# A change to a kernel

A Trainium2 kernel in raw Bass. Each change is traced through the code before it is run; then its result is given, and at the end why.

## The inputs

From the reference program:

~~~python
kernel_name = 'mk_gnn_ffn_d1_gnn_r8_29a998'
~~~

The reference program's inputs, by name, type and shape:

~~~text
x: float32 [6250, 512]
src: int32 [100000]
dst: int32 [100000]
edge_attr_20: float32 [100000, 20]
edge_attr_3: float32 [100000, 3]
edge_weight: float32 [100000]
L0_gnn_W_in2f_s: float32 [128, 128]
L0_gnn_W_in2f_v: float32 [128, 128]
L0_gnn_Wf1: float32 [20, 128]
L0_gnn_bf1: float32 [128]
L0_gnn_Wf2: float32 [128, 768]
L0_gnn_bf2: float32 [768]
L0_gnn_W1_s: float32 [256, 128]
L0_gnn_W1_v: float32 [256, 128]
L0_gnn_W2_s: float32 [128, 128]
L0_gnn_W2_v: float32 [128, 128]
L0_ffn_Wa: float32 [3, 160, 160]
L0_ffn_ba: float32 [3, 160]
L0_ffn_Ws: float32 [3, 160, 160]
L0_ffn_bs: float32 [3, 160]
~~~

## The kernel

This version passes the check below. Parts that the changes do not touch are left out, as marked.

~~~python
from contextlib import ExitStack
import numpy as np
import concourse.bass as bass
from concourse import mybir
F32 = mybir.dt.float32
BF16 = mybir.dt.bfloat16
F16 = mybir.dt.float16
I32 = mybir.dt.int32
ALU = mybir.AluOpType
ACT = mybir.ActivationFunctionType
AX = mybir.AxisListType
N = 6250
E = 100000
C = 128
D = 4 * C
NRBF = 20
P = 125
TPG = 4
GE = TPG * P
NG = E // GE
NT = N // P
WIN = 48
MAXP = (N + WIN - 1) // WIN
NP = N + WIN
# ... lines 25 to 32 left out
LOWS = 1 << LOW_BITS
HIGHS = ((N - 1) >> (BUCKET_BITS + LOW_BITS)) + 1
SRC, RCUT, UNIT, DST = C, C + 1, C + 2, C + 5
ROW = C + 6
class Steps:
    def __init__(self, sem, ahead=0):
        self.sem, self.ahead = sem, ahead
    def start(self, eng):
        if self.ahead:
            eng.sem_inc(self.sem, self.ahead)
    def wait(self, eng, step):
        eng.wait_ge(self.sem, step + 1 + self.ahead)
    def wait_apart(self, eng, step, passed):
        self.wait(eng, step)
        eng.sem_inc(passed, 1)
class Item:
    def __init__(self, g, it, slot, use, total):
        self.g, self.it, self.slot, self.use, self.total = g, it, slot, use, total
        self.first = isinstance(g, int) and g == 0
        self.fresh = isinstance(g, int) and g < 4
    def later(self, n):
        if isinstance(self.g, int) and self.g + n >= self.total:
# ... lines 55 to 60 stand in the diff
    for s in range(lead):
        body(item(k, 0, s, total))
    turns = (total - lead - reach) // 4
    with eng.Fori(0, turns) as i:
        for s in range(4):
            body(item(k, i, s + lead, total))
    for s in range(total - lead - 4 * turns):
        body(item(k, turns, s + lead, total))
def alloc(nc, ctx):
    def sb(name, shape, dt=F32):
        return ctx.enter_context(nc.sbuf_tensor(name, shape, dt))
    def ps(name, shape, dt=F32):
        return ctx.enter_context(nc.psum_tensor(name, shape, dt))
    def sem(name):
        return ctx.enter_context(nc.semaphore(name))
    return sb, ps, sem
def setup_and_nodes(nc, a, keep):
    with ExitStack() as ctx:
        sb, ps, sem = alloc(nc, ctx)
# ... lines 80 to 103 left out
        ident = keep["ident"]
# ... lines 105 to 108 left out
        s_w = sem("s_w")
# ... lines 110 to 134 left out
        def _(sp):
# ... lines 136 to 143 left out
            def load(tile):
                nxt = tile.later(4)
                if nxt:
                    normed.wait(sp, tile.it)
                    sp.dma_start(x_t[:, tile.slot, :], a["x"][bass.ds(nxt.g * P, P), :]).then_inc(s_x[tile.slot], 16)
            over(sp, 0, NT, 4, load)
        @block.gpsimd
        def _(pool):
            pool.memset(ident[:, :], 0.0).then_inc(s_id, 1)
# ... lines 153 to 155 left out
            pool.iota(keep["win_iota_int"][:, :], pattern=[[1, WIN]], base=0, channel_multiplier=0).then_inc(s_win, 1)
# ... lines 157 to 162 left out
            pool.iota(keep["row_iota_int"][:, :], pattern=[[1, C]], base=0, channel_multiplier=0).then_inc(s_win, 1)
            pool.iota(keep["part_iota_int"][:, :], pattern=[[0, 1]], base=0, channel_multiplier=1).then_inc(s_win, 1)
            pool.iota(keep["ends_iota_int"][:, :, :], pattern=[[GE - 1, 2], [GE, NG]], base=0, channel_multiplier=0).then_inc(s_win, 1)
# ... lines 166 to 180 left out
            pool.tensor_tensor(rsq[:, 0, :], rsq[:, 0, :], rsq[:, 1, :], ALU.add).then_inc(s_sq, 1)
            pool.wait_ge(s_sq, 2)
            pool.tensor_tensor(rsq[:, 0, :], rsq[:, 0, :], rsq[:, 2, :], ALU.add).then_inc(s_sq, 1)
            pool.wait_ge(s_ready, 32)
        @block.scalar
        def _(act):
            act.dma_start(wf2_raw[:, :], a["Wf2"][:, 0:D]).then_inc(s_w, 16)
            act.dma_start(bf2_raw[:, :], a["bf2"][:, 0:D].to_broadcast([P, D])).then_inc(s_w, 16)
            act.dma_start(w1_raw[:, 0:2, :], a["W1_s"].rearrange("(f h) c -> f h c", h=2)).then_inc(s_w, 16)
            act.dma_start(w1_raw[:, 2:4, :], a["W1_v"].rearrange("(f h) c -> f h c", h=2)).then_inc(s_w, 16)
            act.dma_start(w2_raw[:, 0, :], a["W2_s"]).then_inc(s_w, 16)
            act.dma_start(w2_raw[:, 1, :], a["W2_v"]).then_inc(s_w, 16)
            copied.start(act)
            for s in range(4):
                act.sem_inc(s_rows_out[s], 16)
            act.wait_ge(s_w_in, 32)
            nc.scalar.mul(w_in_s[:, :, :], w_in[:, :, :], RC).then_inc(s_setup, 1)
            act.wait_ge(s_w, 16 * 6)
# ... lines 199 to 204 left out
            def roots(tile):
                var.wait(act, tile.it)
                nc.scalar.activation(std[:, tile.slot:tile.slot + 1], mv[:, tile.slot, 1:2], ACT.Sqrt,
                                     bias=eps[:, 0:1]).then_inc(root.sem, 1)
            def body(tile):
# ... lines 210 to 214 left out
                act.dma_start(a["table"][bass.ds(tile.g * P, P), :], rows[:, tile.slot, :]).then_inc(s_rows_out[tile.slot], 16)
            def copy(tile):
                turned.wait(act, tile.it)
                projected.wait(act, tile.it - 4)
                nc.scalar.copy(xT[:, tile.slot, :, :], psT[tile.slot][:, :, :]).then_inc(copied.sem, 1)
# ... lines 220 to 228 left out
        def _(pe):
# ... lines 230 to 233 left out
            def turn(tile):
                normed.wait(pe, tile.it)
                copied.wait(pe, tile.it - 4)
                for b in range(4):
                    part = xn[:, tile.slot, 0:C] if b == 0 else xn[:, tile.slot, C + b - 1:C + b - 1 + 3 * C - 2:3]
                    last = nc.tensor.transpose(psT[tile.slot][:, b, :], part, ident[0:P, 0:P])
                last.then_inc(turned.sem, 1)
            def body(tile):
# ... lines 242 to 245 left out
                for b in range(4):
                    last = nc.tensor.matmul(psR[tile.slot][:, b, :], xT[:, tile.slot, b, :],
                                            w_in_s[:, min(b, 1), :], start=True, stop=True)
                last.then_inc(projected.sem, 1)
# ... lines 250 to 252 left out
        def _(dve):
            chain = [0]
            def link(ins):
                chain[0] += 1
                ins.then_inc(s_v, 1)
# ... lines 258 to 269 left out
            def moments(tile):
                dve.wait_ge(s_x[tile.slot], tile.use * 16 + 16)
# ... lines 272 to 282 left out
            def body(tile):
# ... lines 284 to 288 left out
                dve.wait_ge(s_rows_out[tile.slot], tile.use * 16 + 16)
# ... lines 290 to 306 left out
def count_edges(nc, a, keep):
    with ExitStack() as ctx:
        sb, ps, sem = alloc(nc, ctx)
# ... lines 310 to 348 left out
        def _(pe):
            counted.start(pe)
            def count(gr):
                hot_made.wait(pe, gr.it)
                stored.wait(pe, gr.it - 4)
                for t in range(TPG):
                    last = nc.tensor.matmul(ps_c[gr.slot][:, t * LOWS:(t + 1) * LOWS], high_hot[gr.slot][:, t, :],
                                            low4[gr.slot][:, t, :], start=True, stop=True)
                last.then_inc(counted.sem, 1)
# ... lines 358 to 364 left out
        def _(dve):
            chain = [0]
            def link(ins):
                chain[0] += 1
                ins.then_inc(s_v, 1)
# ... lines 370 to 394 left out
            nc.vector.tensor_reduce(row_total[:, :], total[:, :], AX.X, ALU.add).then_inc(s_row, 1)
# ... lines 396 to 400 left out
            for j in range(LOWS):
                ins = nc.vector.scalar_tensor_tensor(out=ended[:, :, :], in0=keep["ends_iota"][0:HIGHS, :, :], scalar=end[:, j:j + 1],
# ... lines 403 to 405 left out
            ins.then_inc(s_ended, 1)
# ... lines 407 to 414 left out
            nc.vector.tensor_scalar(keep["base"][:, :], ps_base[0:1, 0:NG], float(BUCKET), None, ALU.mult)
# ... lines 416 to 422 left out
def place_edges(nc, a, keep):
    with ExitStack() as ctx:
        sb, ps, sem = alloc(nc, ctx)
        fT = [sb(f"fT{s}", [NRBF + 1, GE]) for s in range(4)]
# ... lines 427 to 459 left out
        def _(sp):
            sp.wait_ge(s_ones, 1)
            def load(gr):
                spread_out.wait(sp, gr.it - 4)
                sp.dma_start(fT[gr.slot][0:NRBF, :], a["edge_attr_20"][:, bass.ds(gr.g * GE, GE)]).then_inc(s_f[gr.slot], 16)
# ... lines 465 to 476 left out
        def _(act):
            hidden_read.start(act)
            nc.scalar.preload_act_table_set("natural_log_exp_and_others")
            def body(gr):
# ... lines 481 to 484 left out
                if not gr.fresh:
                    act.wait_ge(s_out[gr.slot], gr.use * 64)
                nc.scalar.activation(rows[gr.slot][:, :, 0:C], ps_h[c][:, :, :], ACT.Relu).then_inc(hidden_read.sem, 1)
# ... lines 488 to 490 left out
                nc.scalar.activation(b[:, :, :], b[:, :, :], ACT.Ln, scale=0.5, bias=keep["half"][0:P, 0:1]).then_inc(log_made.sem, 1)
            over(act, 0, NG, 2, body, lead=4)
        @block.tensor
        def _(pe):
            spread_out.start(pe)
            looked.start(pe)
            def spread(gr):
                pe.wait_ge(s_f[gr.slot], gr.use * 16 + 16)
# ... lines 499 to 505 left out
                for i, out in enumerate((ps_key[gr.slot % 2], ps_high[gr.slot % 2])):
                    for t in range(TPG):
                        last = nc.tensor.matmul(out[:, t * P:(t + 1) * P], keys4[gr.slot][:, t, i:i + 1].to_broadcast([P, C]),
                                                keep["ident16"][0:P, 0:P], start=True, stop=True)
                last.then_inc(spread_out.sem, 1)
            def look_up(gr):
                high_made.wait(pe, gr.it)
                picked_made.wait(pe, gr.it - 1)
                for t in range(TPG):
                    last = nc.tensor.matmul(ps_look[:, t * LOWS:(t + 1) * LOWS], high_T[gr.slot % 2][:, t * P:(t + 1) * P],
                                            keep["places"][:, :, bass.ds(gr.g * TPG + t, 1)].rearrange("p l a -> p (l a)"),
                                            start=True, stop=True)
                last.then_inc(looked.sem, 1)
# ... lines 519 to 525 left out
        def _(dve):
            for st in (keys_made, high_made, ranked, picked_made, row_made):
                st.start(dve)
            for s in range(4):
                ins = nc.vector.memset(fT[s][:, :], 1.0)
            ins.then_inc(s_ones, 1)
            def keys(gr):
                spread_out.wait(dve, gr.it - 4)
                nc.vector.tensor_copy(keyf[gr.slot][:, :], keep["keys"][:, bass.ds(gr.g * TPG, TPG), 0]).then_inc(keyf_made.sem, 1)
                nc.vector.tensor_copy(keys4[gr.slot][:, :, :], keep["keys"][:, bass.ds(gr.g * TPG, TPG), :]).then_inc(keys_made.sem, 1)
            def from_psum(gr):
# ... lines 537 to 543 left out
                for t in range(TPG):
                    ins = nc.vector.scalar_tensor_tensor(out=same[c][:, t, :], in0=ps_key[c][0:P, t * P:(t + 1) * P],
                                                         scalar=keyf[gr.slot][:, t:t + 1], in1=keep["earlier"][0:P, 0:P],
                                                         op0=ALU.is_equal, op1=ALU.mult, accum_out=rank[c][:, t:t + 1])
                ins.then_inc(ranked.sem, 1)
            def to_row(gr):
                c = gr.slot % 2
                looked.wait(dve, gr.it)
                nc.vector.tensor_tensor(picked[c][:, :, :], ps_look[:, 0:TPG * LOWS].rearrange("p (t l) -> p t l", l=LOWS),
                                        keep["low_hot"][:, bass.ds(gr.g * TPG, TPG), :], ALU.mult).then_inc(picked_made.sem, 1)
                picked_made.wait(dve, gr.it)
                nc.vector.tensor_reduce(first_of[c][:, :], picked[c][:, :, :], AX.X, ALU.add).then_inc(first_made.sem, 1)
                log_made.wait(dve, gr.it)
                r = rows[gr.slot]
                nc.vector.tensor_tensor(r[:, :, 0:C], r[:, :, 0:C], size[c][:, :, :], ALU.add)
                nc.vector.tensor_copy(r[:, :, C:ROW], keep["edge"][:, bass.ds(gr.g * TPG, TPG), :])
                ranked.wait(dve, gr.it)
                first_made.wait(dve, gr.it)
                nc.vector.tensor_tensor(place[gr.slot][:, :], first_of[c][:, :], rank[c][:, :], ALU.add).then_inc(row_made.sem, 1)
            keys(item(0, 0, 0, NG))
            keys(item(0, 0, 1, NG))
            from_psum(item(0, 0, 0, NG))
# ... lines 566 to 572 left out
def sum_edges(nc, a, keep):
    with ExitStack() as ctx:
        sb, ps, sem = alloc(nc, ctx)
# ... lines 576 to 580 left out
        cut = [sb(f"cut{s}", [P, TPG, 4]) for s in range(2)]
        eq = sb("eq", [P, TPG, WIN])
        vu = sb("vu", [P, TPG, 3, C])
        dot2 = sb("dot2", [P, TPG, C])
        dot = [sb(f"dot{s}", [P, TPG, C]) for s in range(2)]
# ... lines 586 to 596 stand in the diff
        s_base = sem("s_base")
        s_zero = sem("s_zero")
        s_zero_v = sem("s_zero_v")
        h_turned = Steps(sem("h_turned"), 2)
        h_done = Steps(sem("h_done"), 2)
# ... lines 602 to 611 left out
        sum_made = Steps(sem("sum_made"), 16)
        sum_copied = Steps(sem("sum_copied"), 2)
        out_made = Steps(sem("out_made"), 2)
        added = Steps(sem("added"), 1)
        block = ctx.enter_context(nc.Block())
        def passes(eng):
            return eng.Fori(0, eng.value_load(keep["passes"][0:1, 0:1], min_val=1, max_val=MAXP))
        @block.sync
        def _(sp):
            by_group = a["sorted"].rearrange("(g p t) r -> p g (t r)", p=P, t=TPG)
            with passes(sp) as k:
                def load(gr):
                    sum_made.wait(sp, (gr.it - 4) * TPG + 3)
                    sp.dma_start(rows[gr.slot][:, :, :].rearrange("p t r -> p (t r)"),
                                 by_group[:, bass.ds(gr.g, 1), :].rearrange("p a r -> p (a r)")).then_inc(s_rows[gr.slot], 16)
                over(sp, k, NG, 3, load)
        @block.gpsimd
        def _(pool):
            nc.gpsimd.memset(keep["node_sums"][:, 2:4, :], 0.0).then_inc(s_zero, 1)
            pool.wait_ge(s_zero, 1)
            dot_made.start(pool)
            def wait(steps, step):
                steps.wait_apart(pool, step, s_gate)
            with passes(pool) as k:
                def gather(gr):
                    wait(msg_made, (gr.it - 4) * TPG + 3)
                    pool.wait_ge(s_rows[gr.slot], gr.use * 16 + 16)
                    pool.sem_inc(s_gate, 1)
                    pool.tensor_copy(dst4[gr.slot][:, :], rows[gr.slot][:, :, DST]).then_inc(dst_made.sem, 1)
                    wait(dst_made, gr.it)
                    for t in range(TPG):
                        pool.indirect_dma_start(got[gr.slot][:, t, :, :].rearrange("p b c -> p (b c)"), None, a["table"],
                                                bass.IndirectOffsetOnAxis(ap=dst4[gr.slot][:, t:t + 1], axis=0)
                                                ).then_inc(s_got[gr.slot], 16)
                def dots(gr):
                    wait(vu_made, gr.it)
                    wait(msg_made, (gr.it - 2) * TPG + 3)
                    pool.tensor_tensor(dot2[:, :, :], vu[:, :, 0, :], vu[:, :, 1, :], ALU.add).then_inc(dot_half.sem, 1)
                    wait(dot_half, gr.it)
                    pool.tensor_tensor(dot[gr.slot % 2][:, :, :], dot2[:, :, :], vu[:, :, 2, :], ALU.add).then_inc(dot_made.sem, 1)
                g0 = item(k, 0, 0, NG)
# ... lines 653 to 662 left out
        def _(act):
            vu_made.start(act)
            h_done.start(act)
            sum_copied.start(act)
            with passes(act) as k:
                def copy_hidden(gr):
                    h_turned.wait(act, gr.it)
                    w_made.wait(act, (gr.it - 2) * TPG + 3)
                    nc.scalar.copy(hT[gr.slot % 2][:, :], ps_h[:, 0:GE]).then_inc(h_done.sem, 1)
                def turn(gr):
                    act.wait_ge(s_got[gr.slot], gr.use * 64 + 64)
                    act.wait_ge(s_rows[gr.slot], gr.use * 16 + 16)
                    dot_made.wait(act, gr.it - 1)
                    for t in range(TPG):
                        for i in range(3):
# ... lines 678 to 687 stand in the diff
                def body(gr):
                    nxt = gr.later(1)
# ... lines 690 to 700 stand in the diff
            w_made.start(pe)
            sum_made.start(pe)
            out_made.start(pe)
            with passes(pe) as k:
                def hidden(gr):
                    pe.wait_ge(s_rows[gr.slot], gr.use * 16 + 16)
                    h_done.wait(pe, gr.it - 1)
                    for t in range(TPG):
                        last = nc.tensor.transpose(ps_h[:, t * P:(t + 1) * P], rows[gr.slot][:, t, 0:C], keep["ident"][0:P, 0:P])
                    last.then_inc(h_turned.sem, 1)
# ... lines 711 to 718 left out
                def add_up(slot, it, t):
                    msg_made.wait(pe, it * TPG + t)
                    if t == 0:
                        hot_made.wait(pe, it)
                        sum_copied.wait(pe, it - 2)
                    m, o, acc = msg[t], hot[slot % 2], ps_sum[slot % 2]
                    for b, cols, hots in ((0, slice(0, 1), slice(0, 1)), (1, slice(2, 5), slice(1, 4)),
                                          (2, slice(1, 2), slice(0, 1)), (3, slice(5, 6), slice(0, 1)),
                                          (4, slice(6, 7), slice(0, 1)), (5, slice(7, 8), slice(0, 1))):
                        last = nc.tensor.matmul(acc[:, cols, :].rearrange("p b w -> p (b w)"), m[:, b, :],
                                                o[:, t, hots, :].rearrange("p b w -> p (b w)"),
# ... lines 730 to 746 stand in the diff
                    for t in range(TPG):
                        weights(gr, t)
                        if t >= 2:
                            add_up(gr.slot, gr.it, t - 2)
                        elif not gr.first:
# ... lines 752 to 763 stand in the diff
                s.start(dve)
            nc.vector.memset(keep["node_sums"][:, 0:2, :], 0.0).then_inc(s_zero_v, 1)
            dve.wait_ge(s_zero_v, 1)
            dve.wait_ge(s_zero, 1)
            with passes(dve) as k:
                def numbers(gr):
                    dve.wait_ge(s_rows[gr.slot], gr.use * 16 + 16)
# ... lines 771 to 774 left out
                    nc.vector.tensor_tensor(col[c][:, :], r[:, :, SRC], keep["base_all"][:, bass.ds(gr.g, 1)].to_broadcast([P, TPG]),
                                            ALU.subtract).then_inc(num_made.sem, 1)
                def one_hots(gr):
                    num_made.wait(dve, gr.it)
                    nc.vector.tensor_tensor(eq[:, :, :], keep["win_iota"][:, :].unsqueeze(1).to_broadcast([P, TPG, WIN]),
                                            col[gr.slot % 2][:, :].unsqueeze(2).to_broadcast([P, TPG, WIN]),
                                            ALU.is_equal).then_inc(eq_made.sem, 1)
                def scale_hots(gr):
                    eq_made.wait(dve, gr.it)
                    sum_made.wait(dve, (gr.it - 2) * TPG + 3)
                    c = gr.slot % 2
                    nc.vector.tensor_tensor(hot[c][:, :, :, :], eq[:, :, :].unsqueeze(2).to_broadcast([P, TPG, 4, WIN]),
                                            cut[c][:, :, :].unsqueeze(3).to_broadcast([P, TPG, 4, WIN]),
                                            ALU.mult).then_inc(hot_made.sem, 1)
                def add_bias(gr, t):
                    w_made.wait(dve, gr.it * TPG + t)
                    msg_made.wait(dve, gr.it * TPG + t - 2)
                    nc.vector.tensor_tensor(wb[t % 2][:, :, :], ps_w[t][:, :, :], keep["bias"][:, :, :],
                                            ALU.add).then_inc(biased.sem, 1)
                def messages(gr, t):
                    if t == 0:
                        dve.wait_ge(s_got[gr.slot], gr.use * 64 + 64)
                        dot_made.wait(dve, gr.it)
                    biased.wait(dve, gr.it * TPG + t)
                    sum_made.wait(dve, (gr.it - 1) * TPG + t)
                    m, w, x = msg[t], wb[t % 2], got[gr.slot]
                    nc.vector.tensor_tensor(m[:, 0:2, :], w[:, 0:2, :], x[:, t, 0:1, :].to_broadcast([P, 2, C]), ALU.mult)
# ... lines 802 to 814 stand in the diff
                scale_hots(g0)
# ... lines 816 to 828 stand in the diff
                dve.wait_ge(s_base, k * 2 + 2)
NCH = 25
TPC = NT // NCH
NC_ = TPC * P
SOFT = 5 * NC_
# ... lines 834 to 840 left out
N_WEIGHTS = 36
NF = 5
def finish(nc, a, keep):
    with ExitStack() as ctx:
        sb, ps, sem = alloc(nc, ctx)
        x = sb("x", [P, 4, TPC, D])
        xl = sb("xl", [P, 4, TPC, D])
        st = [sb(f"st{s}", [C, 4, NC_]) for s in range(4)]
        soft = [sb(f"fsoft{s}", [C, SOFT]) for s in range(2)]
        stats = sb("fstats", [P, 4, TPC, 6])
        mv = sb("fmv", [P, 4, TPC, 2])
        std = sb("fstd", [P, 4, TPC])
        rstd = sb("frstd", [P, 4, TPC])
# ... lines 854 to 857 left out
        score = sb("score", [P, 2, TPC, 4, 16])
        best = sb("best", [P, 2, TPC, 4])
        any16 = sb("any16", [P, 2, TPC, 4])
        flags = sb("flags", [P, 2, TPC, 3])
        feats = sb("feats", [P, 2, TPC, 2, NF])
        mask = sb("mask", [P, 4, TPC, 4])
        fT = sb("ffT", [C, 2, 4 * P])
# ... lines 865 to 870 stand in the diff
        yr = sb("yr", [P, TPC, 2])
        yc = sb("yc", [P, TPC])
        hot = sb("fhot", [P, TPC, 2, 16])
        l1 = sb("l1", [C, 3, C])
        l2 = sb("l2", [C, 7, C])
        l3 = sb("l3", [C, 3, 4])
        b2 = sb("b2", [C, 3])
        ps_x = [ps(f"ps_x{t}", [P, 4, C]) for t in range(TPC)]
        ps_f = ps("ps_f", [C, 512])
        ps_l = [ps(f"ps_l{b}", [C, 512]) for b in range(4)]
        ps_y = ps("ps_y", [P, 512])
        y_ps = ps_y[:, 0:TPC * 2 * 4].rearrange("p (t q o) -> p t q o", q=2, o=4)
        s_zero = sem("f_zero")
        s_w = sem("f_w")
# ... lines 885 to 897 left out
        stat = Steps(sem("f_stat"))
        var = Steps(sem("f_var"))
        root = Steps(sem("f_root"))
        inv = Steps(sem("f_inv"))
        normed = Steps(sem("f_normed"))
# ... lines 903 to 910 stand in the diff
        done = Steps(sem("f_done"))
        dve_front = Steps(sem("dve_front"))
# ... lines 913 to 918 stand in the diff
        @block.sync
        def _(sp):
            for s in range(4):
                sp.dma_start(x[:, s, :, :], rows_of[s]).then_inc(s_x[s], 16)
            sp.wait_ge(s_zero, 1)
            wa, ws = a["Wa"], a["Ws"]
            weights = []
            for w, col in ((wa, (0, 0, C, 2, 0)), (ws, (1, 1, C, 2, HI))):
                first_block, _, _, rest_block, at = col
                for r, rows in ((0, slice(0, 2)), (2, slice(FLAG_IN, FLAG_IN + 2))):
                    weights.append((l1[r:r + 2, first_block, :], w[0, rows, 0:C]))
                    weights.append((l1[r:r + 2, rest_block, at:at + HI], w[0, rows, C:GE_DIM]))
            for m, bias in ((0, a["ba"]), (1, a["bs"])):
                weights.append((l1[4:5, m, :], bias[0:1, 0:C]))
                weights.append((l1[4:5, 2, m * HI:(m + 1) * HI], bias[0:1, C:GE_DIM]))
                weights.append((b2[:, m:m + 1], bias[1:2, 0:C].rearrange("a c -> c a")))
                weights.append((b2[m * HI:(m + 1) * HI, 2:3], bias[1:2, C:GE_DIM].rearrange("a c -> c a")))
                for o, q in ((0, RESULT), (2, CARRY_OUT)):
                    weights.append((b3[:, o + m:o + m + 1], bias[2:3, q:q + 1].to_broadcast([P, 1])))
            for m, w in ((0, wa), (1, ws)):
                weights.append((l2[:, 2 * m, :], w[1, 0:C, 0:C]))
                weights.append((l2[m * HI:(m + 1) * HI, 2 * m + 1, :], w[1, C:GE_DIM, 0:C]))
                weights.append((l2[:, 4 + m, m * HI:(m + 1) * HI], w[1, 0:C, C:GE_DIM]))
                weights.append((l2[m * HI:(m + 1) * HI, 6, m * HI:(m + 1) * HI], w[1, C:GE_DIM, C:GE_DIM]))
                for o, q in ((0, RESULT), (2, CARRY_OUT)):
                    weights.append((l3[:, m, o + m:o + m + 1], w[2, 0:C, q:q + 1]))
                    weights.append((l3[m * HI:(m + 1) * HI, 2, o + m:o + m + 1], w[2, C:GE_DIM, q:q + 1]))
            with nc.allow_non_contiguous_dma(reason="a few columns of the weights"):
                for dst, src in weights:
                    sp.dma_start(dst, src).then_inc(s_w, 16)
            assert len(weights) == N_WEIGHTS
            def move(ch):
                done.wait(sp, ch.it)
                sp.dma_start(out_rows[bass.ds(ch.g, 1)].rearrange("a p t d -> (a p) t d") if not isinstance(ch.g, int) else out_rows[ch.g],
                             x[:, ch.slot, :, :]).then_inc(s_out[ch.slot], 16)
                nxt = ch.later(4)
                if nxt:
                    sp.wait_ge(s_out[ch.slot], ch.use * 16 + 16)
                    sp.dma_start(x[:, ch.slot, :, :],
                                 rows_of[bass.ds(nxt.g, 1)].rearrange("a p t d -> (a p) t d") if not isinstance(nxt.g, int) else rows_of[nxt.g]
                                 ).then_inc(s_x[ch.slot], 16)
            over(sp, 0, NCH, 4, move)
            for s in range(4):
                sp.wait_ge(s_out[s], 16 * (NCH // 4 + (s < NCH % 4)))
        @block.gpsimd
        def _(pool):
            def wait(steps, step):
                steps.wait_apart(pool, step, s_gate)
            pool.iota(iota16_int[:, :], pattern=[[1, 16]], base=0, channel_multiplier=0).then_inc(s_iota, 1)
            def fetch(ch):
                wait(w2_done, ch.it - 4)
                pool.tensor_copy(st[ch.slot][:, :, :], keep["node_sums"][:, :, bass.ds(ch.g * NC_, NC_)]).then_inc(sums_here.sem, 1)
            def body(ch):
# ... lines 972 to 974 left out
                pool.tensor_tensor(x[:, ch.slot, :, :], x[:, ch.slot, :, :], xl[:, ch.slot, :, :], ALU.add).then_inc(added.sem, 1)
            pool.wait_ge(s_soft, 1)
            for s in range(3):
                fetch(item(0, 0, s, NCH))
            pool.wait_ge(s_soft, N // SOFT)
            over(pool, 0, NCH, 4, body)
# ... lines 981 to 987 stand in the diff
                if n >= 2:
                    act.wait_ge(s_soft, n - 1)
                nc.scalar.activation(b[:, :], keep["node_sums"][:, 0, n * SOFT:(n + 1) * SOFT], ACT.Abs).then_inc(s_abs, 1)
                act.wait_ge(s_abs, n + 1)
                nc.scalar.activation(b[:, :], b[:, :], ACT.Exp, scale=-1.0).then_inc(s_exp, 1)
                act.wait_ge(s_exp, n + 1)
                nc.scalar.activation(b[:, :], b[:, :], ACT.Ln, scale=0.5, bias=keep["half"][:, 0:1]).then_inc(s_ln, 1)
            def roots(ch):
                var.wait(act, ch.it)
# ... lines 997 to 1015 stand in the diff
            def body(ch):
# ... lines 1017 to 1027 stand in the diff
                s.start(pe)
            def through_w2(ch):
                sums_here.wait(pe, ch.it)
                x1_done.wait(pe, ch.it - 1)
                for t in range(TPC):
                    for b in range(4):
                        last = nc.tensor.matmul(ps_x[t][:, b, :], st[ch.slot][:, b, t * P:(t + 1) * P],
                                                keep["w2"][:, min(b, 1), :], start=True, stop=True)
                last.then_inc(w2_done.sem, 1)
            def turn(ch):
                feats_done.wait(pe, ch.it)
                f_copied.wait(pe, ch.it - 1)
                for q in range(2):
                    for t in range(TPC):
                        last = nc.tensor.transpose(ps_f[0:NF, (q * TPC + t) * P:(q * TPC + t + 1) * P],
                                                   feats[:, ch.slot % 2, t, q, :], keep["ident"][0:P, 0:P])
                last.then_inc(turned.sem, 1)
# ... lines 1045 to 1089 stand in the diff
                s.start(dve)
            for t in (l1, l2, l3):
                nc.vector.memset(t[:, :, :], 0.0)
            nc.vector.memset(b2[:, :], 0.0).then_inc(s_zero, 1)
            nc.vector.memset(feats[:, :, :, :, :], 1.0)
            nc.vector.memset(eps[:, :], EPS)
            nc.vector.memset(fT[:, :, :], 0.0).then_inc(s_zero, 1)
            dve.wait_ge(s_zero, 2)
            for n in range(N // SOFT):
                dve.wait_ge(s_ln, n + 1)
                v = keep["node_sums"][:, 0, n * SOFT:(n + 1) * SOFT]
                nc.vector.scalar_tensor_tensor(out=v, in0=v, scalar=0.0, in1=soft[n % 2][:, :], op0=ALU.max,
                                               op1=ALU.add).then_inc(s_soft, 1)
            dve.wait_ge(s_iota, 1)
            nc.vector.tensor_copy(iota16[:, :], iota16_int[:, :]).then_inc(s_v, 1)
            dve.wait_ge(s_v, 1)
# ... lines 1106 to 1112 stand in the diff
                dve.wait_ge(s_x[c], ch.use * 16 + 16)
                w2_done.wait(dve, ch.it)
                for t in range(TPC):
                    nc.vector.tensor_tensor(x[:, c, t, 0:C], x[:, c, t, 0:C], ps_x[t][:, 0, :], ALU.add)
                    v = x[:, c, t, C:D].rearrange("p (d i) -> p d i", i=3)
                    last = nc.vector.tensor_tensor(v, v, ps_x[t][:, 1:4, :].rearrange("p i d -> p d i"), ALU.add)
                last.then_inc(x1_done.sem, 1)
                x1_done.wait(dve, ch.it)
                for t in range(TPC):
                    last = nc.vector.bn_stats(stats[:, c, t, :], x[:, c, t, :])
                last.then_inc(stat.sem, 1)
                stat.wait_apart(dve, ch.it, s_gate_v)
                for t in range(TPC):
                    last = nc.vector.bn_aggr(mv[:, c, t, :], stats[:, c, t, :])
                last.then_inc(var.sem, 1)
            def decode(ch):
# ... lines 1129 to 1132 left out
                for t in range(TPC):
                    last = nc.vector.tensor_scalar(xl[:, c, t, :], x[:, c, t, :], mv[:, c, t, 0:1], rstd[:, c, t:t + 1],
                                                   ALU.subtract, ALU.mult)
                last.then_inc(normed.sem, 1)
                normed.wait(dve, ch.it)
                nc.vector.scalar_tensor_tensor(out=score[:, h].rearrange("p t n j -> p t (n j)"), in0=xl[:, c, :, NIB:NIB + 64],
                                               scalar=0.5, in1=weight16[:, :, :].rearrange("p n j -> p (n j)").unsqueeze(1).to_broadcast([P, TPC, 64]),
# ... lines 1140 to 1142 left out
                nc.vector.tensor_copy(feats[:, h, :, :, 2:4], xl[:, c, :, FLAG:FLAG + 2].unsqueeze(2).to_broadcast([P, TPC, 2, 2])
# ... lines 1144 to 1157 left out
            def outputs(it, c):
                def step(n, ins):
                    ins.then_inc(dve_tail.sem, 1)
                    dve_tail.wait(dve, it * TAIL + n)
                l3_done.wait(dve, it)
                nc.vector.tensor_tensor(y[:, :, :, :], y_ps, b3[:, :].unsqueeze(1).unsqueeze(1).to_broadcast([P, TPC, 2, 4]),
                                        ALU.add).then_inc(y_read.sem, 1)
                y_read.wait(dve, it)
                for t in range(TPC):
                    ins = nc.vector.tensor_tensor(yy[:, t].rearrange("p q (o m) -> p q o m", m=2), y[:, t].rearrange("p q (o m) -> p q o m", m=2),
                                                  mask[:, c, t, 0:2].unsqueeze(1).unsqueeze(1).to_broadcast([P, 2, 2, 2]), ALU.mult)
                step(0, ins)
                step(1, nc.vector.tensor_tensor(ym[:, :, :, :], yy[:, :, :, 0:4:2], yy[:, :, :, 1:4:2], ALU.add))
# ... lines 1171 to 1173 left out
                nc.vector.tensor_scalar(yr[:, :, :], yr[:, :, :], float(2 ** 23), None, ALU.add).then_inc(dve_tail.sem, 1)
# ... lines 1175 to 1177 left out
                nc.vector.tensor_tensor(hot[:, :, :, :], iota16[:, :].unsqueeze(1).unsqueeze(1).to_broadcast([P, TPC, 2, 16]),
                                        yr[:, :, :].unsqueeze(3).to_broadcast([P, TPC, 2, 16]), ALU.is_equal).then_inc(hot_made.sem, 1)
                hot_made.wait(dve, it)
                for t in range(TPC):
                    ins = nc.vector.tensor_scalar(hot[:, t, :, :], hot[:, t, :, :], mask[:, c, t, 2:3], 2.0, ALU.mult, ALU.mult)
                ins.then_inc(hot_scaled.sem, 1)
                hot_scaled.wait(dve, it)
                added.wait(dve, it)
                o = x[:, c, :, OUTPUT:OUTPUT + 32]
                nc.vector.tensor_tensor(o, o, hot[:, :, :, :].rearrange("p t q j -> p t (q j)"), ALU.add)
                o = x[:, c, :, OUTPUT + 32]
                nc.vector.tensor_tensor(o, o, yc[:, :], ALU.add).then_inc(done.sem, 1)
            hot_made = Steps(s_hot)
            hot_scaled = Steps(s_hot_scaled)
            c0, c1 = (item(0, 0, s, NCH) for s in range(2))
            add_rows(c0)
            add_rows(c1)
            decode(c0)
            def body(ch):
                if ch.later(1):
                    decode(ch.later(1))
                if ch.later(2):
# ... lines 1200 to 1205 stand in the diff
    with ExitStack() as ctx:
        sb, ps, sem = alloc(nc, ctx)
        keep = {
            "ident": sb("ident", [C, C]),
            "w2": sb("w2", [C, 2, C]),
            "half": sb("half", [C, 1]),
        }
        keep.update({
            "base": sb("base", [1, NG], I32),
            "base_all": sb("base_all", [P, NG]),
            "passes": sb("passes", [1, 1], I32),
            "win_iota_int": sb("win_iota_int", [P, WIN], I32),
            "win_iota": sb("win_iota", [P, WIN]),
            "wf2": sb("wf2", [C, 4, C]),
            "bias": sb("bias", [P, 4, C]),
            "w1": sb("w1", [C, 4, C]),
        })
        with ExitStack() as place_ctx:
            sb, ps, sem = alloc(nc, place_ctx)
# ... lines 1225 to 1243 left out
        sb, ps, sem = alloc(nc, ctx)
        keep["node_sums"] = ctx.enter_context(nc.sbuf_tensor("node_sums", [C, 4, NP], F32))
# ... lines 1246 to 1280 left out
~~~

## The check

Each version is built for the chip and then run in the instruction-level simulator with its race detector on. The run must end, and the outputs must be finite and agree with the reference within bounds. A version can fail by a data race, a semaphore race, a deadlock, NaN or inf, wrong values, a read of memory that it has not written, or a refusal by the build. The simulator fills memory that was never written with NaN and refuses most reads of bytes that still belong to an earlier tile. The race detector takes semaphore waits and drains, with what follows from them, as order. Queue order serves between TensorE's matmuls and transposes, except in the row-tile case below; on another engine it does not order a compute instruction's write after an earlier compute instruction's read, whatever the distance. It also counts as data races, when nothing orders them, two engines on one PSUM bank and 32-partition quadrant, reads included; two matmuls from different row tiles of one tiling mode into one bank and quadrant; and two Pool instructions in which different Q7 cores both read or both write the same 16 partitions, the cores being counted from each operand's start partition. A wait on an engine's compute instruction covers its earlier compute instructions. Most reads of SBUF or PSUM bytes last written under another tensor's name are refused, padding included.

## Change 1, to the kernel above

~~~diff
--- before.py
+++ after.py
@@ -55,6 +55,8 @@
             return None
         s = self.slot + n
         return Item(self.g + n, self.it + n, s % 4, self.use + s // 4, self.total)
+    def pair(self, n=0):
+        return self.use * 2 + (self.slot + n) // 2
 def item(k, i, s, total):
     return Item(i * 4 + s, k * total + i * 4 + s, s % 4, k * (total // 4) + i + s // 4, total)
 def over(eng, k, total, reach, body, lead=1):
@@ -586,11 +588,11 @@
         hot = [sb(f"hot{s}", [P, TPG, 4, WIN]) for s in range(2)]
         wb = [sb(f"wb{s}", [P, 4, C]) for s in range(2)]
         msg = [sb(f"msg{s}", [P, 6, C]) for s in range(TPG)]
-        sums = [sb(f"sums{s}", [C, 8, WIN]) for s in range(2)]
+        sums = [sb(f"sums{s}", [C, 8, 2, WIN]) for s in range(2)]
         ps_h = ps("ps_h", [C, 512])
         ps_w = [ps(f"ps_w{t}", [P, 4, C]) for t in range(TPG)]
         ps_sum = [ps(f"ps_sum{s}", [C, 8, WIN]) for s in range(2)]
-        ps_out = ps("ps_out", [C, 8, WIN])
+        ps_out = ps("ps_out", [C, 4, 2, WIN])
         s_rows = [sem(f"s_rows{s}") for s in range(4)]
         s_got = [sem(f"s_got{s}") for s in range(4)]
         s_gate = sem("s_gate")
@@ -678,10 +680,11 @@
                             last = nc.scalar.activation(vu[:, t, i, :], got[gr.slot][:, t, 1 + i, :], ACT.Copy,
                                                         scale=rows[gr.slot][:, t, UNIT + i:UNIT + i + 1])
                     last.then_inc(vu_made.sem, 1)
-                def copy_sums(gr, it):
-                    sum_made.wait(act, it * TPG + 3)
-                    out_made.wait(act, it - 2)
-                    nc.scalar.copy(sums[gr][:, :, :], ps_sum[gr][:, :, :]).then_inc(sum_copied.sem, 1)
+                def copy_sums(after):
+                    sum_made.wait(act, (after.it - 1) * TPG + 3)
+                    out_made.wait(act, after.pair(-1) - 2)
+                    of = (after.slot - 1) % 4
+                    nc.scalar.copy(sums[of // 2][:, :, of % 2, :], ps_sum[of % 2][:, :, :]).then_inc(sum_copied.sem, 1)
                 g0 = item(k, 0, 0, NG)
                 turn(g0)
                 copy_hidden(g0)
@@ -690,11 +693,11 @@
                     if nxt:
                         copy_hidden(nxt)
                     if not gr.first:
-                        copy_sums((gr.slot + 1) % 2, gr.it - 1)
+                        copy_sums(gr)
                     if nxt:
                         turn(nxt)
                 over(act, k, NG, 2, body)
-                copy_sums(1, k * NG + NG - 1)
+                copy_sums(item(k, NG // 4, 0, NG))
         @block.tensor
         def _(pe):
             h_turned.start(pe)
@@ -730,17 +733,17 @@
                                                 start=(t == 0 and b == 0), stop=(t == TPG - 1 and b == 5),
                                                 skip_group_check=True)
                     last.then_inc(sum_made.sem, 1)
-                def through_w1(slot, it):
-                    sum_copied.wait(pe, it)
-                    added.wait(pe, it - 1)
-                    s = sums[slot % 2]
+                def through_w1(after):
+                    sum_copied.wait(pe, after.it - 1)
+                    added.wait(pe, after.it - 3)
+                    s = sums[(after.slot - 1) % 4 // 2]
                     w1 = keep["w1"]
-                    nc.tensor.matmul(ps_out[:, 0, :], w1[:, 0, :], s[:, 0, :], start=True, stop=False, skip_group_check=True)
-                    nc.tensor.matmul(ps_out[:, 0, :], w1[:, 1, :], s[:, 1, :], start=False, stop=False, skip_group_check=True)
-                    v = ps_out[:, 1:4, :].rearrange("p b w -> p (b w)")
-                    nc.tensor.matmul(v, w1[:, 2, :], s[:, 2:5, :].rearrange("p b w -> p (b w)"), start=False, stop=False,
-                                     skip_group_check=True)
-                    nc.tensor.matmul(v, w1[:, 3, :], s[:, 5:8, :].rearrange("p b w -> p (b w)"), start=False, stop=True,
+                    def flat(t):
+                        return t.rearrange("p b g w -> p (b g w)")
+                    nc.tensor.matmul(flat(ps_out[:, 0:1]), w1[:, 0, :], flat(s[:, 0:1]), start=True, stop=False, skip_group_check=True)
+                    nc.tensor.matmul(flat(ps_out[:, 0:1]), w1[:, 1, :], flat(s[:, 1:2]), start=False, stop=False, skip_group_check=True)
+                    nc.tensor.matmul(flat(ps_out[:, 1:4]), w1[:, 2, :], flat(s[:, 2:5]), start=False, stop=False, skip_group_check=True)
+                    nc.tensor.matmul(flat(ps_out[:, 1:4]), w1[:, 3, :], flat(s[:, 5:8]), start=False, stop=True,
                                      skip_group_check=True).then_inc(out_made.sem, 1)
                 hidden(item(k, 0, 0, NG))
                 def body(gr):
@@ -752,12 +755,12 @@
                             add_up(gr.slot + 1, gr.it - 1, t + 2)
                         if t == 0 and gr.later(1):
                             hidden(gr.later(1))
-                        if t == 2 and not gr.first:
-                            through_w1(gr.slot + 1, gr.it - 1)
+                        if t == 2 and gr.slot % 2 == 0 and not gr.first:
+                            through_w1(gr)
                 over(pe, k, NG, 2, body)
                 for t in (2, 3):
                     add_up(1, k * NG + NG - 1, t)
-                through_w1(1, k * NG + NG - 1)
+                through_w1(item(k, NG // 4, 0, NG))
         @block.vector
         def _(dve):
             for s in (biased, num_made, hot_made, msg_made, added):
@@ -802,13 +805,16 @@
                     nc.vector.tensor_tensor(m[:, 2, :], w[:, 2, :], dot[gr.slot % 2][:, t, :], ALU.mult)
                     nc.vector.tensor_tensor(m[:, 3:6, :], w[:, 3:4, :].to_broadcast([P, 3, C]), x[:, t, 1:4, :],
                                             ALU.mult).then_inc(msg_made.sem, 1)
-                def add_window(g, it):
-                    start = dve.value_load(keep["base"][0:1, bass.ds(g, 1)] if not isinstance(g, int) else keep["base"][0:1, g:g + 1],
-                                           min_val=0, max_val=N)
-                    out_made.wait(dve, it)
-                    added.wait(dve, it - 1)
-                    part = keep["node_sums"][:, :, bass.ds(start, WIN)]
-                    nc.vector.tensor_tensor(part, ps_out[:, 0:4, :], part, ALU.add).then_inc(added.sem, 1)
+                def add_windows(after):
+                    for n in range(2):
+                        g = after.g - 2 + n
+                        at = keep["base"][0:1, g:g + 1] if isinstance(g, int) else keep["base"][0:1, bass.ds(g, 1)]
+                        start = dve.value_load(at, min_val=0, max_val=N)
+                        if n == 0:
+                            out_made.wait(dve, after.pair() - 1)
+                        added.wait(dve, after.it - 3 + n)
+                        part = keep["node_sums"][:, :, bass.ds(start, WIN)]
+                        nc.vector.tensor_tensor(part, ps_out[:, :, n, :], part, ALU.add).then_inc(added.sem, 1)
                 g0 = item(k, 0, 0, NG)
                 numbers(g0)
                 one_hots(g0)
@@ -816,13 +822,13 @@
                 def body(gr):
                     for t in range(TPG):
                         add_bias(gr, t)
-                        if t == TPG - 1 and not gr.first:
-                            add_window(gr.g - 1, gr.it - 1)
+                        if t == TPG - 1 and gr.slot % 2 == 0 and not gr.first:
+                            add_windows(gr)
                         if t < 3 and gr.later(1):
                             (numbers, one_hots, scale_hots)[t](gr.later(1))
                         messages(gr, t)
                 over(dve, k, NG, 2, body)
-                add_window(NG - 1, k * NG + NG - 1)
+                add_windows(item(k, NG // 4, 0, NG))
                 e, b = keep["base_all"], keep["base"]
                 nc.vector.tensor_scalar(e[:, :], e[:, :], float(WIN), None, ALU.add).then_inc(s_base, 1)
                 nc.vector.tensor_scalar(b[:, :], b[:, :], float(WIN), float(N), ALU.add, ALU.min).then_inc(s_base, 1)
@@ -865,6 +871,7 @@
         h1 = sb("h1", [C, 3, 4 * P])
         h2 = sb("h2", [C, 2, 3, 4 * P])
         b3 = sb("b3", [P, 4])
+        yT = sb("yT", [4, 2, 4 * P])
         y = sb("y", [P, TPC, 2, 4])
         yy = sb("yy", [P, TPC, 2, 4])
         ym = sb("ym", [P, TPC, 2, 2])
@@ -903,8 +910,8 @@
         feats_done = Steps(sem("feats_done"))
         turned = Steps(sem("f_turned"), 2)
         f_copied = Steps(sem("f_copied"), 1)
-        layer_made = Steps(sem("layer_made"), 12)
-        relu_made = Steps(sem("relu_made"), 4)
+        layer_made = Steps(sem("layer_made"), 14)
+        layer_read = Steps(sem("layer_read"), 7)
         l3_done = Steps(sem("l3_done"), 2)
         y_read = Steps(sem("y_read"), 1)
         added = Steps(sem("f_added"))
@@ -913,6 +920,9 @@
         dve_tail = Steps(sem("dve_tail"))
         s_hot = sem("f_hot")
         s_hot_scaled = sem("f_hot_scaled")
+        OUTS = 7
+        def bank(ch, n):
+            return ps_l[(ch.slot * OUTS + n) % 4]
         block = ctx.enter_context(nc.Block())
         rows_of = a["x"].rearrange("(n t p) d -> n p t d", t=TPC, p=P)
         out_rows = a["out"].rearrange("(n t p) d -> n p t d", t=TPC, p=P)
@@ -981,7 +991,7 @@
         @block.scalar
         def _(act):
             f_copied.start(act)
-            relu_made.start(act)
+            layer_read.start(act)
             nc.scalar.preload_act_table_set("natural_log_exp_and_others")
             for n in range(N // SOFT):
                 b = soft[n % 2]
@@ -997,19 +1007,23 @@
                 nc.scalar.activation(std[:, ch.slot, :], mv[:, ch.slot, :, 1], ACT.Sqrt, bias=eps[:, 0:1]).then_inc(root.sem, 1)
             def copy_feats(ch):
                 turned.wait(act, ch.it)
-                layer_made.wait(act, (ch.it - 2) * 6 + 2)
+                layer_made.wait(act, (ch.it - 2) * OUTS + 2)
                 nc.scalar.copy(fT[0:NF, ch.slot % 2, :], ps_f[0:NF, 0:4 * P]).then_inc(f_copied.sem, 1)
             def relus1(ch):
-                layer_made.wait(act, (ch.it - 1) * 6 + 5)
+                layer_made.wait(act, (ch.it - 1) * OUTS + 6)
                 for b in range(3):
-                    layer_made.wait(act, ch.it * 6 + b)
-                    nc.scalar.activation(h1[:, b, :], ps_l[(ch.slot * 6 + b) % 4][:, 0:4 * P], ACT.Relu).then_inc(relu_made.sem, 1)
+                    layer_made.wait(act, ch.it * OUTS + b)
+                    nc.scalar.activation(h1[:, b, :], bank(ch, b)[:, 0:4 * P], ACT.Relu).then_inc(layer_read.sem, 1)
+            def copy_y(ch):
+                l3_done.wait(act, ch.it - 3)
+                layer_made.wait(act, ch.it * OUTS + 3)
+                nc.scalar.copy(yT[:, (ch.slot - 1) % 2, :], bank(ch, 3)[0:4, 0:4 * P]).then_inc(layer_read.sem, 1)
             def relus2(ch):
-                l3_done.wait(act, ch.it - 2)
+                layer_made.wait(act, (ch.it - 1) * OUTS + 3)
                 for b in range(3):
-                    layer_made.wait(act, ch.it * 6 + 3 + b)
-                    nc.scalar.activation(h2[:, ch.slot % 2, b, :], ps_l[(ch.slot * 6 + 3 + b) % 4][:, 0:4 * P], ACT.Relu,
-                                         bias=b2[:, b:b + 1]).then_inc(relu_made.sem, 1)
+                    layer_made.wait(act, ch.it * OUTS + 4 + b)
+                    nc.scalar.activation(h2[:, ch.slot % 2, b, :], bank(ch, 4 + b)[:, 0:4 * P], ACT.Relu,
+                                         bias=b2[:, b:b + 1]).then_inc(layer_read.sem, 1)
             for s in range(2):
                 roots(item(0, 0, s, NCH))
             copy_feats(item(0, 0, 0, NCH))
@@ -1017,11 +1031,16 @@
                 relus1(ch)
                 if ch.later(1):
                     copy_feats(ch.later(1))
+                if ch.first:
+                    act.sem_inc(layer_read.sem, 1)
+                else:
+                    copy_y(ch)
                 if ch.later(2):
                     roots(ch.later(2))
                 relus2(ch)
             act.wait_ge(s_w, 16 * N_WEIGHTS)
             over(act, 0, NCH, 4, body)
+            copy_y(item(0, NCH // 4, NCH % 4, NCH))
         @block.tensor
         def _(pe):
             for s in (w2_done, turned, layer_made, l3_done):
@@ -1045,45 +1064,53 @@
             def layer1(ch):
                 f_copied.wait(pe, ch.it)
                 for b in range(3):
-                    relu_made.wait(pe, ch.it * 6 + b - 4)
-                    nc.tensor.matmul(ps_l[(ch.slot * 6 + b) % 4][:, 0:4 * P], l1[:, b, :], fT[:, ch.slot % 2, :],
+                    layer_read.wait(pe, ch.it * OUTS + b - 4)
+                    nc.tensor.matmul(bank(ch, b)[:, 0:4 * P], l1[:, b, :], fT[:, ch.slot % 2, :],
                                      start=True, stop=True).then_inc(layer_made.sem, 1)
-            def layer2(ch):
-                relu_made.wait(pe, ch.it * 6 + 2)
-                for b, ins in enumerate((((0, 0), (2, 1)), ((1, 2), (2, 3)), ((0, 4), (1, 5), (2, 6)))):
-                    for n, (i, w) in enumerate(ins):
-                        last = nc.tensor.matmul(ps_l[(ch.slot * 6 + 3 + b) % 4][:, 0:4 * P], l2[:, w, :], h1[:, i, :],
-                                                start=(n == 0), stop=(n == len(ins) - 1))
-                    last.then_inc(layer_made.sem, 1)
+            def layer2(ch, b):
+                layer_read.wait(pe, ch.it * OUTS + 2)
+                ins = (((0, 0), (2, 1)), ((1, 2), (2, 3)), ((0, 4), (1, 5), (2, 6)))[b]
+                for n, (i, w) in enumerate(ins):
+                    last = nc.tensor.matmul(bank(ch, 4 + b)[:, 0:4 * P], l2[:, w, :], h1[:, i, :],
+                                            start=(n == 0), stop=(n == len(ins) - 1))
+                last.then_inc(layer_made.sem, 1)
             def layer3(ch):
-                relu_made.wait(pe, ch.it * 6 + 5)
-                y_read.wait(pe, ch.it - 1)
+                layer_read.wait(pe, ch.it * OUTS - 1)
+                for b in range(3):
+                    last = nc.tensor.matmul(bank(ch, 3)[0:4, 0:4 * P], l3[:, b, :], h2[:, (ch.slot - 1) % 2, b, :],
+                                            start=(b == 0), stop=(b == 2))
+                last.then_inc(layer_made.sem, 1)
+            def turn_back(ch):
+                layer_read.wait(pe, ch.it * OUTS + 3)
+                y_read.wait(pe, ch.it - 2)
                 for q in range(2):
                     for t in range(TPC):
-                        for b in range(3):
-                            at = (q * TPC + t) * P
-                            last = nc.tensor.matmul(y_ps[:, t, q, :], h2[:, ch.slot % 2, b, at:at + P], l3[:, b, :],
-                                                    start=(b == 0), stop=(b == 2))
+                        at = (q * TPC + t) * P
+                        last = nc.tensor.transpose(y_ps[:, t, q, :], yT[:, (ch.slot - 1) % 2, at:at + P], keep["ident"][0:4, 0:4])
                 last.then_inc(l3_done.sem, 1)
-            def before(ch):
-                s = (ch.slot - 1) % 4
-                return Item(None, ch.it - 1, s, None, NCH)
             def body(ch):
                 layer1(ch)
                 if ch.later(2):
                     through_w2(ch.later(2))
                 if ch.later(1):
                     turn(ch.later(1))
+                if ch.first:
+                    pe.sem_inc(layer_made.sem, 1)
+                else:
+                    layer3(ch)
+                layer2(ch, 0)
                 if not ch.first:
-                    layer3(before(ch))
-                layer2(ch)
-            pe.wait_ge(s_w, 16 * N_WEIGHTS)
-            pe.wait_ge(s_zero, 2)
+                    turn_back(ch)
+                layer2(ch, 1)
+                layer2(ch, 2)
             through_w2(item(0, 0, 0, NCH))
             through_w2(item(0, 0, 1, NCH))
+            pe.wait_ge(s_zero, 2)
             turn(item(0, 0, 0, NCH))
+            pe.wait_ge(s_w, 16 * N_WEIGHTS)
             over(pe, 0, NCH, 4, body)
-            layer3(item(0, NCH // 4, 0, NCH))
+            layer3(item(0, NCH // 4, NCH % 4, NCH))
+            turn_back(item(0, NCH // 4, NCH % 4, NCH))
         @block.vector
         def _(dve):
             for s in (x1_done, y_read):
@@ -1106,7 +1133,6 @@
             nc.vector.tensor_scalar(weight16[:, :, :], iota16[:, :].unsqueeze(1).to_broadcast([P, 4, 16]), -1.0, 16.0,
                                     ALU.mult, ALU.add).then_inc(s_v, 1)
             dve.wait_ge(s_v, 2)
-            dve.wait_ge(s_w, 16 * N_WEIGHTS)
             FRONT, TAIL = 4, 5
             def add_rows(ch):
                 c = ch.slot
@@ -1200,6 +1226,7 @@
                     add_rows(ch.later(2))
                 if not ch.first:
                     outputs(ch.it - 1, (ch.slot - 1) % 4)
+            dve.wait_ge(s_w, 16 * N_WEIGHTS)
             over(dve, 0, NCH, 4, body)
             outputs(NCH - 1, (NCH - 1) % 4)
 def build(nc, a):
~~~

### Trace

1. Hunks in the diff's order.
   - `Item.pair` is new: a pair index built from `use` and `slot`.
   - `sums` becomes `[C, 8, 2, WIN]`, two buffers. `ps_out` becomes `[C, 4, 2, WIN]`.
   - ACT `copy_sums(after)`: reads `ps_sum`, writes half of a `sums` buffer. Uses `sum_made`, `out_made`, `sum_copied`.
   - PE `through_w1(after)`: one call per two groups. Uses `sum_copied`, `added`, `out_made`.
   - DVE `add_windows(after)`: two windows per call, two `value_load`s, `added` incremented twice.
   - `finish`: new SBUF `yT [4, 2, 500]`. `layer_read` (ahead 7) replaces `relu_made`, and `layer_made` is ahead 14. `OUTS = 7`, and `bank` picks one of four `ps_l`.
   - ACT `relus1`, `copy_y`, `relus2`, a `sem_inc` in the first body and a closing `copy_y`.
   - PE `layer2` by parts, `layer3` into `ps_l`, `turn_back` into `ps_y`, a `sem_inc` in the first body and closing calls. The weights wait moves on PE and DVE.

2. Loop shape. `NG = 200`, lead 1, reach 2: `turns = 197 // 4 = 49`, so the groups are 0, then 1..196, then 197..199. The closing item is `item(k, 50, 0, 200)`: g 200, slot 0, it 200k+200, use 50k+50.
   `pair(-1)` at it 1 is 0, at it 2 is 0, at it 3 is 1, and at it 4 (slot 0, use 1) is `2 + (-1)//2 = 1`. This equals `(it-1)//2` each time. A pass has 100 pairs, an even number, so buffer parity continues across passes.

3. Is a `sums` half overwritten while PE reads it? `copy_sums` waits `out_made` at `pair(-1) - 2`. For it 5, group 4, pair 2, this is step 0, the earlier user of `sums[0]` (`of = 0`). `through_w1` at it 6 waits `sum_copied` at step 5, which covers groups 4 and 5. Both halves are then written. The overwrite is closed by that `out_made` wait, and PE's read of both halves by `sum_copied.wait(pe, after.it - 1)`.

4. `ps_out` holds 4·2·48·4 = 1536 bytes, one bank. The third matmul writes 288 columns with `start=False` after the first one's `start=True`. The Trainium skill's PSUM page states that the first clears the whole bank's bits, so these columns are overwritten, then added to by the fourth.
   Could PE write while DVE still reads? At it 6, `added.wait(pe, 3)` covers windows 2 and 3, the previous pair. At it 2 the step is -1, value 1, met by the start of 1. DVE waits `out_made` at `pair() - 1`, which is 2 for it 6. The second window waits `added` at step it-2, the first window. Closed.

5. Does the pairing create a wait cycle? At group gr, DVE reaches `add_windows` after `add_bias(gr, 3)`, which needs `weights(gr, 3)`, issued after `through_w1(gr)` at t = 2. That call needs the previous pair's `added` and ACT's copy of group it-1. ACT's copy needs `sum_made` of it-1, issued at t = 1. No cycle. The closing calls use groups 198 and 199, `sum_made` 199·4+3 and pair 99, all produced.

6. `finish` space: `x` and `xl` 32768, `st` 16000, `soft` 10000, `h1` 6000, `h2` 12000, `fT` 4000, `yT` 4000, `l1`–`l3` 5168, `score` 1024: about 90960 bytes. `node_sums` is 100768 and the printed kept tables are near 10 KB. That is about 201 KB of about 208 KiB, with only some small buffers left out.

7. New operands. `layer3` has M = 4 and 500 output columns, within one bank. `copy_y` reads PSUM on ACT into partitions 0..3 of `yT`. The transposes take `[4, 125]` and write `[125, 4]` of `ps_y`. All are legal. `yT` is written by `copy_y` before `turn_back` through `layer_read.wait(pe, ch.it * OUTS + 3)`.

8. Bank rotation. PE's order in a body is layer 1 (n 0..2), layer 3 (n 3), layer 2 (n 4..6). Output j = 7·it + n uses bank j mod 4 and needs `layer_read` at j-4. Layer 1 waits `7·it + b - 4`, layer 3 waits `7·it - 1`, and layer 2 waits `7·it + 2`, at least what its three outputs need. ACT's order is the same. Buffers close for every full body.

9. In body 0 `layer3` and `copy_y` are missing, and `pe.sem_inc(layer_made.sem, 1)` and `act.sem_inc(layer_read.sem, 1)` stand in. Can such an increment overtake? The PSUM page says a sequencer instruction waits only for earlier instructions to be dispatched. PE's value is 14 after the start. ACT's `layer_made.wait(act, 0)` needs 15, which the bare increment could supply if it landed before the first matmul completed. `through_w2` and `turn` lie between, and none of their waits names that matmul's completion. Whether `sem_inc` here belongs to the overtaking class is not printed, so this stays a possible semaphore race.

10. Counts at the end. `NCH = 25`, lead 1, reach 4: `turns = 5`, bodies 0, 1..20, 21..24. Each PE body adds 7 to `layer_made` (body 0: 3 + 1 + 3). After 25 bodies: 14 + 175 = 189.
    The closing calls use `item(0, 6, 1, 25)`: it 25, slot 1. `layer3` waits `layer_read` at 25·7 - 1 = 174, value 175 + 7 = 182. ACT has supplied 7 + 175 = 182, so the wait passes. `layer3` then increments once: `layer_made` = 190.

11. Does the closing `copy_y` wait for that value? It runs `layer_made.wait(act, ch.it * OUTS + 3)`: step 178, value 178 + 1 + 14 = 193. In a full body, steps 7·it + 0..2 come from layer 1 of the same chunk, but chunk 25 has no `layer1`. The three missing increments come from nowhere: after `layer3` the PE stream has only `turn_back`.
    `turn_back` waits `layer_read` at step 178, value 186, while ACT has 182 and could add only the one that `copy_y` carries. Even that would make 183.
    Could an earlier surplus cover the gap? The `start` amounts are already counted in each wait as `ahead`, and body 0's single increments merely stand for n = 3. No surplus exists. ACT stops at 190 < 193, and PE stops at 182 < 186.

12. Consequence: `l3_done` for chunk 24 never arrives. DVE's `outputs(24, 0)` waits `l3_done.wait(dve, 24)`, `done` for chunk 24 is never raised, and SP's `move` waits on it. Four engines stop.

13. The moved weights waits: PE waits `s_w` before `over`, ahead of the first `layer1`. DVE waits before its `over`, ahead of the first `outputs`, which reads `b3`. Both close.

14. Ranking: the closing `copy_y` and `turn_back` counts fail on every schedule by three increments. The bare `sem_inc` of step 9 comes earlier in the run but is only possible. The pair work in `sum_edges` closes. The forecast is a hang at the tail of `finish`.

Verdict before the run: it deadlocks (chance of passing: 3 in 100).

### Result

The version failed with a semaphore race.

~~~text
SemaphoreRace: PE (I-5095) increments semaphore 221:layer_made from 17 to 18 and is not ordered after Activation (I-4751)'s wait for it >= 15, which can be met by PE (I-5074) (incremented it to 15) and also by this update: on hardware the wait may pass after either.
~~~

## Trying a fix

Step 9 found it: 17 to 18 is the bare `pe.sem_inc` in body 0, and 15 is `relus1`'s first wait. The stand-in needs its engine's three earlier increments complete. ACT's `layer_read` stand-in has the same slip; step 11's closing counts are mended too.

~~~diff
--- before.py
+++ after.py
@@ -1015,7 +1015,7 @@
                     layer_made.wait(act, ch.it * OUTS + b)
                     nc.scalar.activation(h1[:, b, :], bank(ch, b)[:, 0:4 * P], ACT.Relu).then_inc(layer_read.sem, 1)
-            def copy_y(ch):
+            def copy_y(ch, n=3):
                 l3_done.wait(act, ch.it - 3)
-                layer_made.wait(act, ch.it * OUTS + 3)
+                layer_made.wait(act, ch.it * OUTS + n)
                 nc.scalar.copy(yT[:, (ch.slot - 1) % 2, :], bank(ch, 3)[0:4, 0:4 * P]).then_inc(layer_read.sem, 1)
             def relus2(ch):
@@ -1033,4 +1033,5 @@
                     copy_feats(ch.later(1))
                 if ch.first:
+                    layer_read.wait(act, 2)
                     act.sem_inc(layer_read.sem, 1)
                 else:
@@ -1041,5 +1042,5 @@
             act.wait_ge(s_w, 16 * N_WEIGHTS)
             over(act, 0, NCH, 4, body)
-            copy_y(item(0, NCH // 4, NCH % 4, NCH))
+            copy_y(item(0, NCH // 4, NCH % 4, NCH), 0)
         @block.tensor
         def _(pe):
@@ -1081,6 +1082,6 @@
                                             start=(b == 0), stop=(b == 2))
                 last.then_inc(layer_made.sem, 1)
-            def turn_back(ch):
-                layer_read.wait(pe, ch.it * OUTS + 3)
+            def turn_back(ch, n=3):
+                layer_read.wait(pe, ch.it * OUTS + n)
                 y_read.wait(pe, ch.it - 2)
                 for q in range(2):
@@ -1096,4 +1097,5 @@
                     turn(ch.later(1))
                 if ch.first:
+                    layer_made.wait(pe, 2)
                     pe.sem_inc(layer_made.sem, 1)
                 else:
@@ -1111,5 +1113,5 @@
             over(pe, 0, NCH, 4, body)
             layer3(item(0, NCH // 4, NCH % 4, NCH))
-            turn_back(item(0, NCH // 4, NCH % 4, NCH))
+            turn_back(item(0, NCH // 4, NCH % 4, NCH), 0)
         @block.vector
         def _(dve):
~~~

PE waits for 17 and ACT for 10 before their stand-ins, so each increment follows those that the other engine's waits count. Both self-waits name instructions already issued and add no cycle. At the end `copy_y` waits for 190, which the closing `layer3` supplies, and `turn_back` for 183, which `copy_y` supplies; banks and buffers are unchanged. The left-out lines of `decode` and `outputs` remain the main risk. Chance of passing: 87 in 100.

The patched version passed the check.

The pass confirms the two self-waits and the new closing counts together, in the simulator only; the patched version was not run on a chip. The patch cures the fault and keeps the change. One sentence before the run needs correcting: in body 0 the first wait of `relus1` is for 14, at step -1, which `start` meets; its wait for 15 is the second, at b = 0. The `layer_read` wait and the two closing counts were never tested alone, so none is proven separately.

## Why change 1 failed

The rule is on the Trainium skill's PSUM page: sem ops are sequencer instructions, which wait only for earlier engine instructions to be dispatched, not completed. The bare increment was therefore not ordered after the increments that ACT's wait counted, and by the message it was not ordered after that wait either. Before the change no increment stood in for a skipped output: after the `start` amounts, the printed lines raised `layer_made` and `relu_made` only by `then_inc` on matmuls and activations.

By the same page a chip is exposed too: an early bump lets ACT read a bank that PE has not finished writing, with stale data or `PSUM_COLLISION`. Not run.

The trace in hindsight. Step 9 found the reported fault, then left it as a possible race: "Whether `sem_inc` here belongs to the overtaking class is not printed". The PSUM page that it cites lists sem ops among sequencer-only instructions, so this was settled. Step 14 then ranked it below the tail hang as "only possible". The check asks whether an order exists, not whether the overtaking happens, so an unordered increment in body 0 is reported long before the tail. Step 9 also did not follow the mirror increment on `layer_read`: PE's `layer2` wants 10, which ACT's bare bump could supply early.

The hang of steps 10 to 12 recounts correctly: `layer_made` reaches 190 against 193, `layer_read` 182 against 186. The race stopped the run first, so no run showed the hang, and the forecast of step 14 and the verdict named the wrong failure.

To carry over. When a bare `sem_inc` stands in for a skipped engine instruction on a semaphore that engine instructions also raise, check that it is ordered after the increments that the other engine's waits count, for example by a wait of the issuing engine on its own earlier ones, or after those waits themselves. If neither holds, and a wait of the other engine can be met by an engine instruction's increment and also by this one, count it as a semaphore race from its first trip, ahead of any hang at the loop's tail.
